# A change to a kernel

A Trainium2 kernel in raw Bass. Each change is traced through the code before it is run; then its result is given, and at the end why.

## The inputs

The reference program's inputs, by name, type and shape:

~~~text
x: float32 [3125, 64]
src: int32 [53125]
dst: int32 [53125]
edge_attr_64: float32 [53125, 64]
L0_gnn_W: float32 [64, 64]
L1_gnn_W_msg: float32 [2, 192, 128]
L1_gnn_b_msg: float32 [2, 128]
L1_gnn_W_ih: float32 [2, 128, 192]
L1_gnn_W_hh: float32 [2, 64, 192]
L1_gnn_b_ih: float32 [2, 192]
L1_gnn_b_hh: float32 [2, 192]
~~~

## The kernel

This version passes the check below. Parts that the changes do not touch are left out, as marked.

~~~python
from contextlib import ExitStack
import concourse.bass as bass
from concourse import mybir
N, H, E = 3125, 64, 53125
P = 125
NB = N // P
EC = E // P
GD, WIN = 5, 128
NG = N // GD
SD, SC = 25, 4
NS = N // SD
SWIN = SC * 128
XMAX2 = float(2 ** 30)
LO = 2048.0
EPS = 1e-5
TILE = 4 * P
NT = 7
UNITS = 3 + (NG + 3) // 4
ITS = 15
KW = 126
def blocks_of(t):
    return range(4 * t, min(4 * t + 4, NB))
class Chain:
    def __init__(self, eng, sem):
        self.eng, self.sem, self.n = eng, sem, 0
    def add(self, ins):
        self.n += 1
        ins.then_inc(self.sem, 1)
    def wait(self):
        self.eng.wait_ge(self.sem, self.n)
    def done(self, ins):
        self.add(ins)
        self.wait()
def build(nc, x, src, dst, e, w0, w_msg, b_msg, w_ih, w_hh, b_ih, b_hh, out):
    f32, f16, bf16, i32 = mybir.dt.float32, mybir.dt.float16, mybir.dt.bfloat16, mybir.dt.int32
    ALU, ACT = mybir.AluOpType, mybir.ActivationFunctionType
    ctx = ExitStack()
    with ctx:
        def sb(name, shape, dt=f32):
            return ctx.enter_context(nc.sbuf_tensor(name, shape, dt))
        def sem(name):
            return ctx.enter_context(nc.semaphore(name))
        big = sb("big", [128, (NB * N + 1) // 2])
        HE = sb("HE", [128, N])
        rdeg = sb("rdeg", [128, N])
        X0 = sb("X0", [128, NB, H])
        work = sb("work", [128, 7400])
        ident = sb("ident", [128, 128])
        onesb = sb("onesb", [128, 128], bf16)
        loscale = sb("loscale", [128, 1])
        eps_col = sb("eps_col", [128, 1])
        w0t = sb("w0t", [128, H])
        w_he = [sb(f"w_he{r}", [128, 4 * H]) for r in range(2)]
        w_ag = [sb(f"w_ag{r}", [128, 3 * H]) for r in range(2)]
        bias3 = [sb(f"bias3{r}", [3, 4 * H], bf16) for r in range(2)]
        flag = sb("flag", [1, 1], i32)
        A3 = big[:, :].bitcast(f16)[:, 0:NB * N].rearrange("p (s d) -> p s d", s=NB)
        def carve(base):
            at = [0]
            def take(n, dt=f32):
                words = n if dt in (f32, i32) else (n + 1) // 2
                piece = base[:, at[0]:at[0] + words]
                at[0] += words
                assert at[0] <= base.shape[1], at[0]
                return piece if dt == f32 else piece.bitcast(dt)[:, 0:n]
            return take
        take = carve(work)
        iota_k = take(128, bf16)
        iota_d = take(SD)
        lo2 = take(2 * NG, bf16).rearrange("p (g t) -> p g t", t=2)
        hi2 = take(2 * NG, bf16).rearrange("p (g t) -> p g t", t=2)
        ecode = take(SC * NS).rearrange("p (s c) -> p s c", c=SC)
        one_lo = [take(10 * 128, bf16).rearrange("p (g k) -> p g k", g=10) for _ in range(2)]
        one_hi = [take(10 * KW, bf16).rearrange("p (g k) -> p g k", g=10) for _ in range(2)]
# ... lines 75 to 77 left out
        take = carve(work)
        parts = [take(NB * 2 * H, f16).rearrange("p (b f) -> p b f", b=NB) for _ in range(2)]
        H1 = take(NB * H).rearrange("p (b f) -> p b f", b=NB)
        agg = [take(TILE) for _ in range(2)]
        rz = take(4 * 2 * H).rearrange("p (b f) -> p b f", b=4)
        cand = take(4 * H).rearrange("p (b f) -> p b f", b=4)
        rest = take(4 * H).rearrange("p (b f) -> p b f", b=4)
        bst = take(6 * 4).rearrange("p (b s) -> p b s", b=4)
        mv = take(2 * NB).rearrange("p (b s) -> p b s", b=NB)
        rstd = take(NB)
        take = carve(big)
        dst_i = take(EC + 1, i32)
        src_i = take(EC, i32)
        dst_f, src_f = take(EC + 1), take(EC)
        q5, hi_f, tmp_f, key = take(EC), take(EC), take(EC), take(EC)
        ones = take(128)
        thr = take(6)
        gbase = take(NG)
        sbase = take(NS)
        diag = take(128)
        cnt_row, row_f, ptr_f = take(6), take(6), take(6)
        row_i, ptr_i = take(6, i32), take(6, i32)
# ... lines 100 to 132 left out
        PS = ctx.enter_context(nc.psum_tensor("PS", [128, 8, 512], f32))
        def bank(b, cols=512, rows=128, n=1):
            return PS[0:rows, b, 0:cols] if n == 1 else PS[0:rows, b:b + n, 0:cols]
        one_eb = one_e.bitcast(bf16).rearrange("p s c (d t) -> p s c d t", t=2)
        W_LOADS = 16 * (2 + 2 * (4 + 2 * 3))
        key_dram = nc.dram_tensor("key_scratch", [E], f32).ap()
        h_dram = nc.dram_tensor("h_scratch", [N, H], f32).ap()
# ... lines 140 to 142 left out
        consts = sem("consts")
# ... lines 144 to 148 left out
        stats_ready, stats_sum, flag_ready = sem("stats_ready"), sem("stats_sum"), sem("flag_ready")
# ... lines 150 to 152 left out
        onee_ready = sem("onee_ready")
        unit_ready, unit_free = sem("unit_ready"), sem("unit_free")
        esum_ready, esum_free = sem("esum_ready"), sem("esum_free")
        e_in = [sem(f"e_in{i}") for i in range(8)]
        e_used = sem("e_used")
        estart_ready = sem("estart_ready")
        build_c = sem("build_c")
        parts_ready = sem("parts_ready")
        sweep_ready, agg_ready = sem("sweep_ready"), sem("agg_ready")
        gates_ready, gates_free = sem("gates_ready"), sem("gates_free")
        var_ready, std_ready = sem("var_ready"), sem("std_ready")
        rz_ready, cand_ready, tanh_ready = sem("rz_ready"), sem("cand_ready"), sem("tanh_ready")
        h_ready, rest_ready, rest_used = sem("h_ready"), sem("rest_ready"), sem("rest_used")
        ht_ready, he_ready = sem("ht_ready"), sem("he_ready")
        idx_ok, estage_in = sem("idx_ok"), sem("estage_in")
        cand_used, w0t_ready = sem("cand_used"), sem("w0t_ready")
        y_ready, out_done = sem("y_ready"), sem("out_done")
        gen_c, stage_in, gone_ready, gused = sem("gen_c"), sem("stage_in"), sem("gone_ready"), sem("gused")
        pass_zeroed, pass_done, sums_ready = sem("pass_zeroed"), sem("pass_done"), sem("sums_ready")
        gz_ready, hstore, idx_set, neg_ready = sem("gz_ready"), sem("hstore"), sem("idx_set"), sem("neg_ready")
        block = ctx.enter_context(nc.Block())
        @block.sync
        def _(sp):
            sp.dma_start(dst_i[0:P, 0:EC], dst.rearrange("(p c) -> p c", c=EC)).then_inc(dst_in, 16)
            sp.wait_ge(consts, 1)
            sp.dma_start(dst_i[0:P - 1, EC:EC + 1], dst[EC:E].rearrange("(p c) -> p c", c=EC)[:, 0:1],
                         allow_slow_non_contiguous=True).then_inc(dst_in, 16)
            sp.dma_start(src_i[0:P, :], src.rearrange("(p c) -> p c", c=EC)).then_inc(src_in, 16)
            sp.dma_start(X0[0:P, :, :], x.rearrange("(b p) f -> p b f", p=P)).then_inc(x_in, 16)
            sp.wait_ge(key_ready, 1)
            sp.dma_start(key_dram.rearrange("(p c) -> p c", c=EC), key[0:P, :]).then_inc(key_out, 16)
# ... lines 184 to 187 left out
            def usual():
                sp.wait_ge(estart_ready, 1)
                for s in range(8):
                    load_window(s, s)
                with sp.Fori(1, ITS) as it:
                    for s in range(8):
                        sp.wait_ge(e_used, it * 8 + (s - 7))
                        load_window(it * 8 + s, s)
                for s in range(5):
                    sp.wait_ge(e_used, ITS * 8 + s - 7)
                    load_window(ITS * 8 + s, s)
            def general():
                sp.wait_ge(gz_ready, 2)
                e3 = e.rearrange("(p c) f -> p c f", c=EC)
                with sp.Fori(0, EC) as c:
                    sp.wait_ge(gused, c + (EC + 1))
                    sp.dma_start(stage[0:P, H:2 * H], e3[:, bass.ds(c, 1), :].rearrange("p c f -> p (c f)")
                                 ).then_inc(estage_in, 16)
                for r, hbuf in ((1, X0), (2, H1)):
                    sp.wait_ge(h_ready, NT * r)
                    sp.dma_start(h_dram3, hbuf[0:P, :, :]).then_inc(hstore, 16)
                    sp.wait_ge(hstore, 16 * r)
            sp.wait_ge(flag_ready, 1)
            bad_inputs = sp.value_load(flag[0:1, 0:1], min_val=0, max_val=5)
            with sp.If(bad_inputs == 0):
# ... lines 213 to 215 left out
            sp.wait_ge(y_ready, 1)
            sp.dma_start(out3, H1[0:P, :, :]).then_inc(out_done, 16)
            sp.wait_ge(out_done, 16)
        @block.gpsimd
        def _(pool):
            pool.memset(dst_i[:, EC:EC + 1], N).then_inc(consts, 1)
            pool.memset(ones, 1.0).then_inc(consts, 1)
            pool.memset(onesb[:, :], 1.0).then_inc(consts, 1)
            pool.memset(ident[:, :], 0.0).then_inc(pool_c, 1)
            pool.wait_ge(pool_c, 1)
            pool.affine_select(out=ident[:, :], in_=ident[:, :], compare_op=ALU.not_equal, fill=1.0, base=0,
                               pattern=[[-1, 128]], channel_multiplier=1).then_inc(consts, 1)
            pool.iota(thr[:, 0:5], pattern=[[GD * P, 5]], base=0, channel_multiplier=GD,
                      allow_small_or_imprecise_dtypes=True).then_inc(consts, 1)
            pool.iota(thr[:, 5:6], pattern=[[0, 1]], base=0, channel_multiplier=SD,
                      allow_small_or_imprecise_dtypes=True).then_inc(consts, 1)
            pool.memset(stats, 0.0).then_inc(consts, 1)
            pool.memset(loscale[0:H, :], 1.0).then_inc(consts, 1)
            pool.wait_ge(consts, 8)
            pool.memset(loscale[H:128, :], 1.0 / LO).then_inc(consts, 1)
            pool.wait_ge(consts, 9)
            pool.memset(eps_col[:, :], EPS).then_inc(consts, 1)
            pool.iota(iota_k, pattern=[[1, 128]], base=0, channel_multiplier=0,
                      allow_small_or_imprecise_dtypes=True).then_inc(consts, 1)
            pool.iota(iota_d, pattern=[[1, SD]], base=0, channel_multiplier=0,
                      allow_small_or_imprecise_dtypes=True).then_inc(consts, 1)
            for j, total in enumerate((E, E, N, E - N, N * H)):
                pool.memset(bad[0:1, j:j + 1], float(total)).then_inc(consts, 1)
            pool.wait_ge(rows_ready, 1)
            dst_rows = dst.rearrange("(r c) -> r c", c=EC)
            for j in range(6):
                pool.indirect_dma_start(out=found_i[0:P, j, :], out_offset=None, in_=dst_rows,
                                        in_offset=bass.IndirectOffsetOnAxis(ap=row_i[0:P, j:j + 1], axis=0)
                                        ).then_inc(found, 16)
            pool.iota(gbase, pattern=[[P, NG]], base=0, channel_multiplier=0,
                      allow_small_or_imprecise_dtypes=True).then_inc(consts, 1)
            pool.iota(sbase, pattern=[[SD, NS]], base=0, channel_multiplier=0,
                      allow_small_or_imprecise_dtypes=True).then_inc(consts, 1)
            pool.wait_ge(ptrs_ready, 1)
            pool.wait_ge(key_out, 16)
# ... lines 256 to 263 left out
            def general():
                pool.iota(iota_n, pattern=[[1, N]], base=0, channel_multiplier=0,
                          allow_small_or_imprecise_dtypes=True).then_inc(gz_ready, 1)
                pool.memset(zero_st, 0.0).then_inc(pass_zeroed, 1)
                pool.memset(stage, 1.0).then_inc(pass_zeroed, 1)
                pool.wait_ge(gused, EC + 1)
                pool.memset(stage[:, 0:H], 0.0).then_inc(gz_ready, 1)
                pool.wait_ge(gused, 2 * EC + 1)
                pool.memset(stage[:, H:2 * H], 0.0).then_inc(gz_ready, 1)
                for r in range(3):
                    if r:
                        pool.wait_ge(hstore, 16 * r)
                    table = x if r == 0 else h_dram
                    with pool.Fori(0, EC) as c:
                        pool.wait_ge(gused, c + ((2 + r) * EC + 1))
                        pool.tensor_copy(idx_now[0:P, :], src_i[0:P, bass.ds(c, 1)]).then_inc(idx_set, 1)
                        pool.wait_ge(idx_set, c + (r * EC + 1))
                        pool.sem_inc(idx_ok, 1)
                        pool.indirect_dma_start(out=stage[0:P, 0:H], out_offset=None, in_=table,
                                                in_offset=bass.IndirectOffsetOnAxis(ap=idx_now[0:P, 0:1], axis=0)
                                                ).then_inc(stage_in, 16)
            pool.wait_ge(flag_ready, 1)
            bad_inputs = pool.value_load(flag[0:1, 0:1], min_val=0, max_val=5)
            with pool.If(bad_inputs == 0):
                pool.wait_ge(flag_ready, 1)
            with pool.Else():
                general()
        @block.vector
        def _(dve):
            ch = Chain(dve, dve_c)
            v = nc.vector
            MAGIC = 12582912.0
            dve.wait_ge(dst_in, 32)
            ch.done(v.tensor_copy(dst_f[0:P, :], dst_i[0:P, :]))
            dve.wait_ge(consts, 17)
            v.tensor_scalar(diag[0:P, 0:P], ident[0:P, 0:P], dst_f[0:P, 0:1], None, ALU.mult).then_inc(first_diag, 1)
            ch.done(v.tensor_scalar(q5[0:P, :], dst_f[0:P, 0:EC], 0.2, -0.4, ALU.mult, ALU.add))
            ch.done(v.tensor_scalar(q5[0:P, :], q5[0:P, :], MAGIC, -MAGIC, ALU.add, ALU.add))
            dve.wait_ge(first_row, 1)
            for j in range(6):
                ch.add(v.tensor_scalar(found_f[0:P, j, 0:P], bank(0, P, P), thr[0:P, j:j + 1], None, ALU.is_lt,
# ... lines 305 to 336 left out
            v.tensor_copy(estart_i[0:1, :], bank(3, NS, 1)).then_inc(estart_ready, 1)
            dve.wait_ge(ewin_in, 16)
            v.tensor_copy(ewin_f[0:P, :], ewin_i[0:P, :]).then_inc(ewin_ready, 1)
            dve.wait_ge(win_t, 1)
            ch.done(v.tensor_copy(key_i[:, 0:500], bank(0, 500)))
            ch.done(v.tensor_copy(key_i[:, 500:NG], bank(1, NG - 500)))
            dve.wait_ge(consts, 19)
            ch.done(v.tensor_scalar(lo_i, key_i, 127, None, ALU.bitwise_and))
            ch.done(v.tensor_scalar(hi_i, key_i, 7, None, ALU.logical_shift_right))
            v.tensor_copy(lo2, lo_i.unsqueeze(2).to_broadcast([128, NG, 2]))
            ch.done(v.tensor_tensor(hi_c, hi_i, gbase, ALU.subtract))
            v.tensor_copy(hi2, hi_c.unsqueeze(2).to_broadcast([128, NG, 2]))
            ch.done(v.tensor_scalar(ok_g, hi_c, 0.0, None, ALU.is_ge))
# ... lines 350 to 383 left out
            dve.wait_ge(w0t_ready, 1)
            v.tensor_scalar(w0t[:, :], bank(6, H), loscale[:, 0:1], None, ALU.mult).then_inc(w_done, 1)
            def build_step(it, ng, ns):
                dve.wait_ge(esum_ready, it + 1)
                for k in range(0, ns, 4):
                    m = min(4, ns - k)
                    v.tensor_tensor(one_e[:, k:k + m, :, :],
                                    ecode[:, bass.ds(it * 8 + k, m), :].unsqueeze(3).to_broadcast([128, m, SC, SD]),
                                    iota_d.unsqueeze(1).unsqueeze(1).to_broadcast([128, m, SC, SD]),
                                    ALU.is_equal).then_inc(onee_ready, 1)
                for h in range((ng + 9) // 10):
                    m = min(10, ng - 10 * h)
                    dve.wait_ge(unit_ready, it * 10 + (1, 3, 6, 8)[h])
                    for two, codes, w in ((one_lo[h % 2], lo2, 128), (one_hi[h % 2], hi2, KW)):
                        v.tensor_tensor(
                            two[:, 0:m, :].rearrange("p g (k t) -> p g k t", t=2),
                            codes[:, bass.ds(it * 40 + 10 * h, m), :].unsqueeze(2).to_broadcast([128, m, w // 2, 2]),
                            iota_k[:, 0:w].rearrange("p (k t) -> p k t", t=2).unsqueeze(1).to_broadcast([128, m, w // 2, 2]),
                            ALU.is_equal).then_inc(one_ready, 1)
                cols = bass.ds(it * 200, ns * SD)
                dve.wait_ge(esum_ready, it + 2)
                v.reciprocal(rdeg[:, cols], bank(6, ns * SD)).then_inc(build_c, 1)
                dve.wait_ge(build_c, it + 1)
                v.tensor_tensor(HE[H:128, cols], PS[H:128, 5, 0:ns * SD], rdeg[H:128, cols], ALU.mult
                                ).then_inc(esum_free, 1)
            def mean(T, t, gen):
                w = len(blocks_of(t)) * P
                if T >= 2:
                    dve.wait_ge(gates_ready, T - 1)
                if gen:
                    from_ = sums[:, TILE * t:TILE * t + w]
                else:
                    dve.wait_ge(sweep_ready, T + 1)
                    from_ = bank(T % 2, w)
                v.tensor_tensor(agg[T % 2][:, 0:w], from_, rdeg[:, TILE * t:TILE * t + w], ALU.mult
                                ).then_inc(agg_ready, 1)
            def moments(y, t):
                for i, b in enumerate(blocks_of(t)):
                    ch.add(v.bn_stats(bst[0:P, i, :], y[0:P, b, :]))
                ch.wait()
                for i, b in enumerate(blocks_of(t)):
                    ch.add(v.bn_aggr(mv[0:P, b, :], bst[0:P, i, :]))
                ch.wait()
            def normalize(y, blks):
                for b in blks:
                    ch.add(v.tensor_scalar(y[0:P, b, :], y[0:P, b, :], mv[0:P, b, 0:1], rstd[0:P, b:b + 1],
                                           ALU.subtract, ALU.mult))
                ch.wait()
            def hand_over(T, h, t, gen):
                blks = blocks_of(t)
                sl = slice(blks[0], blks[-1] + 1)
                if gen:
                    dve.sem_inc(h_ready, 1)
                    return
                p = parts[(T // NT + 1) % 2]
                v.tensor_copy(p[0:P, sl, 0:H], h[0:P, sl, :]).then_inc(h_ready, 1)
                dve.wait_ge(h_ready, T + 1)
                if T >= 1:
                    dve.wait_ge(rest_used, T)
                v.tensor_tensor(rest[0:P, 0:len(blks), :], h[0:P, sl, :], p[0:P, sl, 0:H], ALU.subtract
                                ).then_inc(rest_ready, 1)
            def gcn(t, gen):
                T, blks = t, blocks_of(t)
                n, sl = len(blks), slice(blks[0], blks[-1] + 1)
                mean(T, t, gen)
                dve.wait_ge(gates_ready, T + 1)
                ins = v.tensor_tensor(X0[0:P, sl, :], X0[0:P, sl, :],
                                      bank(2 + 2 * (T % 2), n * H, P).rearrange("p (b f) -> p b f", f=H), ALU.add)
                ins.then_inc(gates_free, 1)
                dve.wait_ge(gates_free, T + 1)
                moments(X0, t)
                v.tensor_copy(rstd[0:P, sl], mv[0:P, sl, 1]).then_inc(var_ready, 1)
                dve.wait_ge(std_ready, T + 1)
                ch.done(v.reciprocal(rstd[0:P, sl], rstd[0:P, sl]))
                normalize(X0, blks)
                hand_over(T, X0, t, gen)
            def gru(r, t, gen):
                T, blks = NT * (r + 1) + t, blocks_of(t)
                n, sl = len(blks), slice(blks[0], blks[-1] + 1)
                old = X0 if r == 0 else H1
                gates = bank(2 + 2 * (T % 2), 512, P, 2).rearrange("p a (b f) -> p (a b) f", b=2)
                mean(T, t, gen)
                dve.wait_ge(rz_ready, T - NT + 1)
                ch.done(v.tensor_tensor(cand[0:P, 0:n, :], rz[0:P, 0:n, 0:H], gates[:, 0:n, 3 * H:4 * H], ALU.mult))
                v.tensor_tensor(cand[0:P, 0:n, :], cand[0:P, 0:n, :], gates[:, 0:n, 2 * H:3 * H], ALU.add
                                ).then_inc(gates_free, 1)
                dve.wait_ge(tanh_ready, T - NT + 1)
                ch.done(v.tensor_tensor(H1[0:P, sl, :], old[0:P, sl, :], cand[0:P, 0:n, :], ALU.subtract))
                ch.done(v.tensor_tensor(H1[0:P, sl, :], H1[0:P, sl, :], rz[0:P, 0:n, H:2 * H], ALU.mult))
                v.tensor_tensor(H1[0:P, sl, :], H1[0:P, sl, :], cand[0:P, 0:n, :], ALU.add).then_inc(cand_used, 1)
                dve.wait_ge(cand_used, T - NT + 1)
                if r == 0:
                    hand_over(T, H1, t, gen)
                else:
                    ch.done(v.tensor_tensor(H1[0:P, sl, :], H1[0:P, sl, :], X0[0:P, sl, :], ALU.add))
                    moments(H1, t)
            def rounds(gen):
                for t in range(NT):
                    gcn(t, gen)
                for r in range(2):
                    if gen:
                        neg_h(r)
                        general_pass(3 + r)
                    for t in range(NT):
                        gru(r, t, gen)
                v.tensor_copy(rstd[0:P, :], mv[0:P, :, 1]).then_inc(var_ready, 1)
                dve.wait_ge(std_ready, NT + 1)
                ch.done(v.reciprocal(rstd[0:P, :], rstd[0:P, :]))
                normalize(H1, range(NB))
                dve.sem_inc(y_ready, 1)
            def usual():
                dve.sem_inc(esum_free, 1)
                with dve.Fori(0, ITS) as it:
                    build_step(it, 40, 8)
                build_step(ITS, 25, 5)
                dve.wait_ge(unit_ready, UNITS)
                ch.done(v.tensor_copy(parts[0][0:P, :, 0:H], X0[0:P, :, :]))
                ch.done(v.tensor_tensor(H1[0:P, :, :], X0[0:P, :, :], parts[0][0:P, :, 0:H], ALU.subtract))
                v.tensor_scalar(parts[0][0:P, :, H:2 * H], H1[0:P, :, :], LO, None, ALU.mult).then_inc(parts_ready, 1)
                rounds(False)
            def general_pass(q):
                with dve.Fori(0, EC) as c:
                    dve.wait_ge(gused, c + (q * EC + 1))
                    v.tensor_scalar(one_n[0:P, :], iota_n[0:P, :], dst_f[0:P, bass.ds(c, 1)], None, ALU.is_equal
                                    ).then_inc(gone_ready, 1)
                dve.wait_ge(pass_done, q + 1)
                for t in range(NT):
                    w = len(blocks_of(t)) * P
                    ch.add(v.tensor_copy(sums[:, TILE * t:TILE * t + w], bank(t, w)))
                ch.wait()
                dve.sem_inc(sums_ready, 1)
            def neg_h(r):
                dve.wait_ge(he_ready, NT * (r + 1))
                ch.done(v.tensor_tensor(hneg[0:H, :], maskm1[0:H, :], HE[0:H, :], ALU.mult))
                v.tensor_copy(hneg[H:H + 1, :], maskm1[H:H + 1, :]).then_inc(neg_ready, 1)
            def general():
                dve.wait_ge(gz_ready, 1)
                for r in range(2):
                    ch.done(v.tensor_copy(wg_l[r][:, 0:H], wmt[r][:, 0:H]))
                    v.tensor_copy(wg_l[r][:, H:H + 1], bm_in[r]).then_inc(gen_c, 1)
                for r in range(2):
                    dve.wait_ge(gen_c, 3 + r)
                    ch.done(v.tensor_copy(w_gen[r][0:H + 1, 0:3 * H], bank(r, 3 * H, H + 1)))
                    v.memset(w_gen[r][0:H + 1, 3 * H:4 * H], 0.0).then_inc(neg_ready, 1)
                general_pass(0)
                ch.done(v.tensor_scalar(maskm1, sums, 1.0, -1.0, ALU.min, ALU.add))
                ch.done(v.tensor_scalar(sums, sums, 1.0, None, ALU.max))
                ch.done(v.reciprocal(rdeg[:, :], sums))
                general_pass(1)
                ch.done(v.tensor_tensor(HE[H:128, :], sums[H:128, :], rdeg[H:128, :], ALU.mult))
                general_pass(2)
                rounds(True)
# ... lines 536 to 544 left out
        def _(act):
# ... lines 546 to 548 left out
            for r in range(2):
                act.dma_start(wm_in[r][0:H, :, :], w_msg[r].rearrange("(c p) k -> p c k", p=H)).then_inc(w_in, 16)
                act.dma_start(wi_in[r], w_ih[r]).then_inc(w_in, 16)
                act.dma_start(wh_in[r][0:H, :], w_hh[r]).then_inc(w_in, 16)
                act.dma_start(bm_in[r], b_msg[r].rearrange("(k o) -> k o", o=1)).then_inc(w_in, 16)
                for k in range(3):
                    act.dma_start(bi_in[r][k:k + 1, :], b_ih[r:r + 1, :]).then_inc(w_in, 16)
                    act.dma_start(bh_in[r][k:k + 1, :], b_hh[r:r + 1, :]).then_inc(w_in, 16)
            act.wait_ge(w_in, W_LOADS)
            for r in range(2):
                act.activation(bm3[r], bm_in[r].to_broadcast([128, 3]), ACT.Copy).then_inc(act_c, 1)
                act.wait_ge(wt_ready, r + 1)
                act.activation(wmt[r], bank(6 + r, 4 * H), ACT.Copy).then_inc(wt_copied, 1)
            def unit(it, u, n):
                act.wait_ge(unit_ready, it * 10 + (u + 4))
                act.activation(
                    A3[:, :, bass.ds(it * 200 + 20 * u, n * GD)].rearrange("p s (g d) -> p s g d", g=n),
                    bank(u % 5, n * P).rearrange("p (g s d) -> p s g d", g=n, d=GD), ACT.Copy
                ).then_inc(unit_free, 1)
            def rounds(gen):
                def hand_over(T, t):
                    blks = blocks_of(t)
                    n, w, sl = len(blks), len(blks) * P, slice(blks[0], blks[-1] + 1)
                    if not gen:
                        act.wait_ge(rest_ready, T + 1)
                        a.activation(parts[(T // NT + 1) % 2][0:P, sl, H:2 * H], rest[0:P, 0:n, :], ACT.Copy,
                                     scale=LO).then_inc(rest_used, 1)
                    act.wait_ge(ht_ready, T + 1)
                    a.activation(HE[0:H, TILE * t:TILE * t + w], bank(6, w, H), ACT.Copy).then_inc(he_ready, 1)
                for t in range(NT):
                    blks = blocks_of(t)
                    sl = slice(blks[0], blks[-1] + 1)
                    act.wait_ge(var_ready, t + 1)
                    a.activation(rstd[0:P, sl], rstd[0:P, sl], ACT.Sqrt, bias=eps_col[0:P, 0:1]).then_inc(std_ready, 1)
                    hand_over(t, t)
                for r in range(2):
                    for t in range(NT):
                        T, n = NT * (r + 1) + t, len(blocks_of(t))
                        gates = bank(2 + 2 * (T % 2), 512, P, 2).rearrange("p a (b f) -> p (a b) f", b=2)
                        act.wait_ge(gates_ready, T + 1)
                        if T > NT:
                            act.wait_ge(cand_used, T - NT)
                        a.activation(rz[0:P, 0:n, :], gates[:, 0:n, 0:2 * H], ACT.Sigmoid).then_inc(rz_ready, 1)
                        act.wait_ge(gates_free, T + 1)
                        a.activation(cand[0:P, 0:n, :], cand[0:P, 0:n, :], ACT.Tanh).then_inc(tanh_ready, 1)
                        if r == 0:
                            hand_over(T, t)
                act.wait_ge(var_ready, NT + 1)
                a.activation(rstd[0:P, :], rstd[0:P, :], ACT.Sqrt, bias=eps_col[0:P, 0:1]).then_inc(std_ready, 1)
            def usual():
                act.sem_inc(unit_free, 5)
                with act.Fori(0, ITS) as it:
                    for u in range(10):
                        unit(it, u, 4)
                for u in range(7):
                    unit(ITS, u, 4 if u < 6 else 1)
                rounds(False)
            act.wait_ge(flag_ready, 1)
            bad_inputs = act.value_load(flag[0:1, 0:1], min_val=0, max_val=5)
            with act.If(bad_inputs == 0):
                usual()
# ... lines 610 to 612 left out
        def _(pe):
            mm = nc.tensor.matmul
            pe.wait_ge(first_diag, 1)
            mm(bank(0, P, P), ones[0:P, 0:P], diag[0:P, 0:P], start=True, stop=True).then_inc(first_row, 1)
            pe.wait_ge(w_in, W_LOADS)
            for r in range(2):
# ... lines 619 to 643 left out
            def build_step(it, ng, ns):
                def adjacency(h):
                    m = min(10, ng - 10 * h)
                    pe.wait_ge(one_ready, it * 8 + (2 * h + 2))
                    for i in range(m):
                        g = 10 * h + i
                        u, k = g // 4, g % 4
                        if k == 0:
                            pe.wait_ge(unit_free, it * 10 + (u + 1))
                        ins = mm(bank(u % 5)[:, k * P:k * P + P], one_lo[h % 2][:, i, :], one_hi[h % 2][:, i, 0:P],
                                 start=True, stop=True)
                        if k == 3 or g == ng - 1:
                            ins.then_inc(unit_ready, 1)
                def edge_features(k):
                    m = min(4, ns - k)
                    pe.wait_ge(onee_ready, it * 2 + (k // 4 + 1))
                    for s in range(k, k + m):
                        pe.wait_ge(e_in[s], it * 16 + 16)
                        for c in range(SC):
                            ins = mm(PS[H:128, 5, s * SD:(s + 1) * SD], ering[:, s, c, :], one_e[:, s, c, :],
                                     start=(c == 0), stop=(c == SC - 1))
                        ins.then_inc(e_used, 1)
                halves = (ng + 9) // 10
                pe.wait_ge(esum_free, it + 1)
                adjacency(0)
                edge_features(0)
                adjacency(1)
                edge_features(4)
                for c in range(SC):
                    ins = mm(bank(6, ns * SD).rearrange("p (s d) -> p s d", d=SD), onesb[:, :],
                             one_eb[:, 0:ns, c, :, 1], start=(c == 0), stop=(c == SC - 1))
                ins.then_inc(esum_ready, 1)
                for h in range(2, halves):
                    adjacency(h)
            def sweep(T, t):
                w = len(blocks_of(t)) * P
                if t == 0:
                    if T == 0:
                        pe.wait_ge(parts_ready, 1)
                    else:
                        pe.wait_ge(h_ready, T)
                        pe.wait_ge(rest_used, T)
                if T >= 2:
                    pe.wait_ge(agg_ready, T - 1)
                p = parts[(T // NT) % 2]
                for s in range(NB):
                    ins = mm(bank(T % 2, w), p[0:P, s, :], A3[0:P, s, TILE * t:TILE * t + w],
                             start=(s == 0), stop=(s == NB - 1))
                ins.then_inc(sweep_ready, 1)
            def dense(T, t, gen):
                if T >= 2:
                    pe.wait_ge(gates_free, T - 1)
                pe.wait_ge(agg_ready, T + 1)
                r = T // NT - 1
                for i, b in enumerate(blocks_of(t)):
                    mean = agg[T % 2][:, i * P:(i + 1) * P]
                    own = HE[:, b * P:(b + 1) * P]
                    if r < 0:
                        ins = mm(PS[0:P, 2 + 2 * (T % 2), i * H:(i + 1) * H], mean, w0t[:, :], start=True, stop=True)
                        continue
                    at = 2 + 2 * (T % 2) + i // 2
                    lo = (i % 2) * 4 * H
                    mm(PS[0:P, at, lo:lo + 4 * H], own, w_he[r][:, :], start=True, stop=False)
                    mm(PS[0:P, at, lo:lo + 3 * H], mean, w_ag[r][:, :], start=False, stop=False)
                    if gen:
                        mm(PS[0:P, at, lo:lo + 4 * H], hneg[0:H + 1, b * P:(b + 1) * P], w_gen[r][0:H + 1, :],
                           start=False, stop=False)
                    ins = mm(PS[0:P, at, lo:lo + 4 * H], onesb[0:3, 0:P], bias3[r][0:3, :], start=False, stop=True)
                ins.then_inc(gates_ready, 1)
            def transposed(T, t, h):
                pe.wait_ge(h_ready, T + 1)
                if T >= 1:
                    pe.wait_ge(he_ready, T)
                for i, b in enumerate(blocks_of(t)):
                    ins = nc.tensor.transpose(bank(6, 512, H)[:, i * P:(i + 1) * P], h[0:P, b, :], ident[0:P, 0:P])
                ins.then_inc(ht_ready, 1)
            def rounds(gen):
                for rnd in range(3):
                    if gen:
                        general_pass(2 + rnd)
                    h = (X0, H1, None)[rnd]
                    if rnd:
                        pe.wait_ge(he_ready, NT * rnd)
                    if not gen:
                        sweep(NT * rnd, 0)
                    for t in range(NT):
                        T = NT * rnd + t
                        if not gen and t + 1 < NT:
                            sweep(T + 1, t + 1)
                        dense(T, t, gen)
                        if t and h is not None:
                            transposed(T - 1, t - 1, h)
                    if h is not None:
                        transposed(NT * rnd + NT - 1, NT - 1, h)
            def usual():
                pe.sem_inc(unit_ready, 3)
                pe.sem_inc(esum_ready, 1)
                with pe.Fori(0, ITS) as it:
                    build_step(it, 40, 8)
                build_step(ITS, 25, 5)
                pe.wait_ge(unit_free, 5 + UNITS - 3)
                pe.wait_ge(esum_free, ITS + 2)
                rounds(False)
            def general_pass(q):
                if q:
                    pe.wait_ge(sums_ready, q)
                if q > 2:
                    pe.wait_ge(he_ready, NT * (q - 2))
                    pe.wait_ge(gates_free, NT * (q - 2))
                    pe.wait_ge(neg_ready, 2 + q - 2)
                if q == 0:
                    pe.wait_ge(pass_zeroed, 2)
                tiles = [(t, len(blocks_of(t)) * P) for t in range(NT)]
                for t, w in tiles:
                    mm(bank(t, w), zero_st[0:P, :], iota_n[0:P, TILE * t:TILE * t + w], start=True, stop=False)
                with pe.Fori(0, EC) as c:
                    pe.wait_ge(gone_ready, c + (q * EC + 1))
                    if q == 1:
                        pe.wait_ge(estage_in, c * 16 + 16)
                    if q >= 2:
                        pe.wait_ge(stage_in, c * 16 + ((q - 2) * EC + 1) * 16)
                    for t, w in tiles:
                        ins = mm(bank(t, w), stage[0:P, :], one_n[0:P, TILE * t:TILE * t + w], start=False, stop=False)
                    ins.then_inc(gused, 1)
                for t, w in tiles:
                    ins = mm(bank(t, w), zero_st[0:P, :], iota_n[0:P, TILE * t:TILE * t + w], start=False, stop=True)
                ins.then_inc(pass_done, 1)
            def general():
                pe.wait_ge(gen_c, 2)
                for r in range(2):
                    mm(bank(r, 3 * H, H + 1), wg_l[r], wi_in[r], start=True, stop=True).then_inc(gen_c, 1)
                pe.wait_ge(neg_ready, 2)
                pe.wait_ge(gz_ready, 1)
                pe.sem_inc(gused, 1)
                general_pass(0)
                general_pass(1)
                rounds(True)
# ... lines 781 to 787 left out
_INS = ["x", "src", "dst", "edge_attr_64", "L0_gnn_W", "L1_gnn_W_msg", "L1_gnn_b_msg", "L1_gnn_W_ih", "L1_gnn_W_hh",
        "L1_gnn_b_ih", "L1_gnn_b_hh"]
def kernel(**inputs):
# ... lines 791 to 795 left out
    for name in _INS:
        a = np.ascontiguousarray(inputs[name])
        arrays[f"in_{name}"] = a
        args.append(nc.dram_tensor(f"in_{name}", a.shape, mybir.dt.from_np(a.dtype), kind="ExternalInput").ap())
    out = nc.dram_tensor("out_0", (N, H), mybir.dt.float32, kind="ExternalOutput").ap()
# ... lines 801 to 804 left out
~~~

## The check

Each version is built for the chip and then run in the instruction-level simulator with its race detector on. The run must end, and the outputs must be finite and agree with the reference within bounds. A version can fail by a data race, a semaphore race, a deadlock, NaN or inf, wrong values, a read of memory that it has not written, or a refusal by the build. The simulator fills memory that was never written with NaN and refuses most reads of bytes that still belong to an earlier tile.

## Change 1, to the kernel above

~~~diff
--- before.py
+++ after.py
@@ -46,6 +46,7 @@
         X0 = sb("X0", [128, NB, H])
         work = sb("work", [128, 7400])
         ident = sb("ident", [128, 128])
+        ones = sb("ones", [128, 128])
         onesb = sb("onesb", [128, 128], bf16)
         loscale = sb("loscale", [128, 1])
         eps_col = sb("eps_col", [128, 1])
@@ -85,12 +86,13 @@
         bst = take(6 * 4).rearrange("p (b s) -> p b s", b=4)
         mv = take(2 * NB).rearrange("p (b s) -> p b s", b=NB)
         rstd = take(NB)
+        rnode = take(NB)
+        rdiag = rz.rearrange("p b f -> p (b f)")[:, 0:TILE].rearrange("p (b c) -> p b c", c=P)
         take = carve(big)
         dst_i = take(EC + 1, i32)
         src_i = take(EC, i32)
         dst_f, src_f = take(EC + 1), take(EC)
         q5, hi_f, tmp_f, key = take(EC), take(EC), take(EC), take(EC)
-        ones = take(128)
         thr = take(6)
         gbase = take(NG)
         sbase = take(NS)
@@ -156,7 +158,6 @@
         e_in = [sem(f"e_in{i}") for i in range(8)]
         e_used = sem("e_used")
         estart_ready = sem("estart_ready")
-        build_c = sem("build_c")
         parts_ready = sem("parts_ready")
         sweep_ready, agg_ready = sem("sweep_ready"), sem("agg_ready")
         gates_ready, gates_free = sem("gates_ready"), sem("gates_free")
@@ -164,6 +165,8 @@
         rz_ready, cand_ready, tanh_ready = sem("rz_ready"), sem("cand_ready"), sem("tanh_ready")
         h_ready, rest_ready, rest_used = sem("h_ready"), sem("rest_ready"), sem("rest_used")
         ht_ready, he_ready = sem("ht_ready"), sem("he_ready")
+        esum_copied, deg_ready, rdiag_ready = sem("esum_copied"), sem("deg_ready"), sem("rdiag_ready")
+        spread_ready, rdeg_ready, emean_ready = sem("spread_ready"), sem("rdeg_ready"), sem("emean_ready")
         idx_ok, estage_in = sem("idx_ok"), sem("estage_in")
         cand_used, w0t_ready = sem("cand_used"), sem("w0t_ready")
         y_ready, out_done = sem("y_ready"), sem("out_done")
@@ -219,7 +222,7 @@
         @block.gpsimd
         def _(pool):
             pool.memset(dst_i[:, EC:EC + 1], N).then_inc(consts, 1)
-            pool.memset(ones, 1.0).then_inc(consts, 1)
+            pool.memset(ones[:, :], 1.0).then_inc(consts, 1)
             pool.memset(onesb[:, :], 1.0).then_inc(consts, 1)
             pool.memset(ident[:, :], 0.0).then_inc(pool_c, 1)
             pool.wait_ge(pool_c, 1)
@@ -239,6 +242,8 @@
                       allow_small_or_imprecise_dtypes=True).then_inc(consts, 1)
             pool.iota(iota_d, pattern=[[1, SD]], base=0, channel_multiplier=0,
                       allow_small_or_imprecise_dtypes=True).then_inc(consts, 1)
+            for two in one_lo:
+                pool.memset(two[:, :, KW:128], 0.0).then_inc(consts, 1)
             for j, total in enumerate((E, E, N, E - N, N * H)):
                 pool.memset(bad[0:1, j:j + 1], float(total)).then_inc(consts, 1)
             pool.wait_ge(rows_ready, 1)
@@ -285,7 +290,11 @@
             pool.wait_ge(flag_ready, 1)
             bad_inputs = pool.value_load(flag[0:1, 0:1], min_val=0, max_val=5)
             with pool.If(bad_inputs == 0):
-                pool.wait_ge(flag_ready, 1)
+                for t in range(NT):
+                    cols = slice(TILE * t, TILE * t + len(blocks_of(t)) * P)
+                    pool.wait_ge(rdeg_ready, t + 1)
+                    nc.gpsimd.tensor_tensor(HE[H:128, cols], HE[H:128, cols], rdeg[H:128, cols], ALU.mult
+                                            ).then_inc(emean_ready, 1)
             with pool.Else():
                 general()
         @block.vector
@@ -295,7 +304,7 @@
             MAGIC = 12582912.0
             dve.wait_ge(dst_in, 32)
             ch.done(v.tensor_copy(dst_f[0:P, :], dst_i[0:P, :]))
-            dve.wait_ge(consts, 17)
+            dve.wait_ge(consts, 19)
             v.tensor_scalar(diag[0:P, 0:P], ident[0:P, 0:P], dst_f[0:P, 0:1], None, ALU.mult).then_inc(first_diag, 1)
             ch.done(v.tensor_scalar(q5[0:P, :], dst_f[0:P, 0:EC], 0.2, -0.4, ALU.mult, ALU.add))
             ch.done(v.tensor_scalar(q5[0:P, :], q5[0:P, :], MAGIC, -MAGIC, ALU.add, ALU.add))
@@ -340,7 +349,7 @@
             dve.wait_ge(win_t, 1)
             ch.done(v.tensor_copy(key_i[:, 0:500], bank(0, 500)))
             ch.done(v.tensor_copy(key_i[:, 500:NG], bank(1, NG - 500)))
-            dve.wait_ge(consts, 19)
+            dve.wait_ge(consts, 21)
             ch.done(v.tensor_scalar(lo_i, key_i, 127, None, ALU.bitwise_and))
             ch.done(v.tensor_scalar(hi_i, key_i, 7, None, ALU.logical_shift_right))
             v.tensor_copy(lo2, lo_i.unsqueeze(2).to_broadcast([128, NG, 2]))
@@ -394,19 +403,22 @@
                 for h in range((ng + 9) // 10):
                     m = min(10, ng - 10 * h)
                     dve.wait_ge(unit_ready, it * 10 + (1, 3, 6, 8)[h])
-                    for two, codes, w in ((one_lo[h % 2], lo2, 128), (one_hi[h % 2], hi2, KW)):
+                    for two, codes in ((one_lo[h % 2], lo2), (one_hi[h % 2], hi2)):
                         v.tensor_tensor(
-                            two[:, 0:m, :].rearrange("p g (k t) -> p g k t", t=2),
-                            codes[:, bass.ds(it * 40 + 10 * h, m), :].unsqueeze(2).to_broadcast([128, m, w // 2, 2]),
-                            iota_k[:, 0:w].rearrange("p (k t) -> p k t", t=2).unsqueeze(1).to_broadcast([128, m, w // 2, 2]),
+                            two[:, 0:m, 0:KW].rearrange("p g (k t) -> p g k t", t=2),
+                            codes[:, bass.ds(it * 40 + 10 * h, m), :].unsqueeze(2).to_broadcast([128, m, KW // 2, 2]),
+                            iota_k[:, 0:KW].rearrange("p (k t) -> p k t", t=2).unsqueeze(1).to_broadcast([128, m, KW // 2, 2]),
                             ALU.is_equal).then_inc(one_ready, 1)
-                cols = bass.ds(it * 200, ns * SD)
-                dve.wait_ge(esum_ready, it + 2)
-                v.reciprocal(rdeg[:, cols], bank(6, ns * SD)).then_inc(build_c, 1)
-                dve.wait_ge(build_c, it + 1)
-                v.tensor_tensor(HE[H:128, cols], PS[H:128, 5, 0:ns * SD], rdeg[H:128, cols], ALU.mult
-                                ).then_inc(esum_free, 1)
+            def spread(t):
+                blks = blocks_of(t)
+                if t:
+                    dve.wait_ge(spread_ready, t)
+                v.tensor_tensor(rdiag[0:P, 0:len(blks), :], ident[0:P, 0:P].unsqueeze(1).to_broadcast([P, len(blks), P]),
+                                rnode[0:P, blks[0]:blks[-1] + 1].unsqueeze(2).to_broadcast([P, len(blks), P]),
+                                ALU.mult).then_inc(rdiag_ready, 1)
             def mean(T, t, gen):
+                if T < NT and not gen:
+                    dve.wait_ge(rdeg_ready, t + 1)
                 w = len(blocks_of(t)) * P
                 if T >= 2:
                     dve.wait_ge(gates_ready, T - 1)
@@ -445,11 +457,10 @@
             def gcn(t, gen):
                 T, blks = t, blocks_of(t)
                 n, sl = len(blks), slice(blks[0], blks[-1] + 1)
-                mean(T, t, gen)
                 dve.wait_ge(gates_ready, T + 1)
-                ins = v.tensor_tensor(X0[0:P, sl, :], X0[0:P, sl, :],
-                                      bank(2 + 2 * (T % 2), n * H, P).rearrange("p (b f) -> p b f", f=H), ALU.add)
-                ins.then_inc(gates_free, 1)
+                v.tensor_tensor(X0[0:P, sl, :], X0[0:P, sl, :],
+                                bank(2 + 2 * (T % 2), n * H, P).rearrange("p (b f) -> p b f", f=H), ALU.add
+                                ).then_inc(gates_free, 1)
                 dve.wait_ge(gates_free, T + 1)
                 moments(X0, t)
                 v.tensor_copy(rstd[0:P, sl], mv[0:P, sl, 1]).then_inc(var_ready, 1)
@@ -462,7 +473,6 @@
                 n, sl = len(blks), slice(blks[0], blks[-1] + 1)
                 old = X0 if r == 0 else H1
                 gates = bank(2 + 2 * (T % 2), 512, P, 2).rearrange("p a (b f) -> p (a b) f", b=2)
-                mean(T, t, gen)
                 dve.wait_ge(rz_ready, T - NT + 1)
                 ch.done(v.tensor_tensor(cand[0:P, 0:n, :], rz[0:P, 0:n, 0:H], gates[:, 0:n, 3 * H:4 * H], ALU.mult))
                 v.tensor_tensor(cand[0:P, 0:n, :], cand[0:P, 0:n, :], gates[:, 0:n, 2 * H:3 * H], ALU.add
@@ -478,25 +488,30 @@
                     ch.done(v.tensor_tensor(H1[0:P, sl, :], H1[0:P, sl, :], X0[0:P, sl, :], ALU.add))
                     moments(H1, t)
             def rounds(gen):
-                for t in range(NT):
-                    gcn(t, gen)
-                for r in range(2):
-                    if gen:
-                        neg_h(r)
-                        general_pass(3 + r)
+                for rnd in range(3):
+                    if gen and rnd:
+                        neg_h(rnd - 1)
+                        general_pass(2 + rnd)
                     for t in range(NT):
-                        gru(r, t, gen)
+                        if rnd == 0 and not gen:
+                            spread(t)
+                        mean(NT * rnd + t, t, gen)
+                        if rnd == 0:
+                            gcn(t, gen)
+                        else:
+                            gru(rnd - 1, t, gen)
                 v.tensor_copy(rstd[0:P, :], mv[0:P, :, 1]).then_inc(var_ready, 1)
                 dve.wait_ge(std_ready, NT + 1)
                 ch.done(v.reciprocal(rstd[0:P, :], rstd[0:P, :]))
                 normalize(H1, range(NB))
                 dve.sem_inc(y_ready, 1)
             def usual():
-                dve.sem_inc(esum_free, 1)
                 with dve.Fori(0, ITS) as it:
                     build_step(it, 40, 8)
                 build_step(ITS, 25, 5)
                 dve.wait_ge(unit_ready, UNITS)
+                dve.wait_ge(deg_ready, 1)
+                ch.done(v.reciprocal(rnode[0:P, :], bank(7, NB, P)))
                 ch.done(v.tensor_copy(parts[0][0:P, :, 0:H], X0[0:P, :, :]))
                 ch.done(v.tensor_tensor(H1[0:P, :, :], X0[0:P, :, :], parts[0][0:P, :, 0:H], ALU.subtract))
                 v.tensor_scalar(parts[0][0:P, :, H:2 * H], H1[0:P, :, :], LO, None, ALU.mult).then_inc(parts_ready, 1)
@@ -565,7 +580,16 @@
                     A3[:, :, bass.ds(it * 200 + 20 * u, n * GD)].rearrange("p s (g d) -> p s g d", g=n),
                     bank(u % 5, n * P).rearrange("p (g s d) -> p s g d", g=n, d=GD), ACT.Copy
                 ).then_inc(unit_free, 1)
+            def edge_sums(it, ns):
+                cols = bass.ds(it * 200, ns * SD)
+                act.wait_ge(esum_ready, it + 2)
+                act.activation(HE[H:128, cols], PS[H:128, 5, 0:ns * SD], ACT.Copy).then_inc(esum_copied, 1)
+                act.activation(rdeg[0:1, cols], PS[0:1, 6, 0:ns * SD], ACT.Copy).then_inc(esum_free, 1)
             def rounds(gen):
+                def spread(t):
+                    w = len(blocks_of(t)) * P
+                    act.wait_ge(spread_ready, t + 1)
+                    a.activation(rdeg[:, TILE * t:TILE * t + w], bank(7, w), ACT.Copy).then_inc(rdeg_ready, 1)
                 def hand_over(T, t):
                     blks = blocks_of(t)
                     n, w, sl = len(blks), len(blks) * P, slice(blks[0], blks[-1] + 1)
@@ -575,9 +599,13 @@
                                      scale=LO).then_inc(rest_used, 1)
                     act.wait_ge(ht_ready, T + 1)
                     a.activation(HE[0:H, TILE * t:TILE * t + w], bank(6, w, H), ACT.Copy).then_inc(he_ready, 1)
+                if not gen:
+                    spread(0)
                 for t in range(NT):
                     blks = blocks_of(t)
                     sl = slice(blks[0], blks[-1] + 1)
+                    if not gen and t + 1 < NT:
+                        spread(t + 1)
                     act.wait_ge(var_ready, t + 1)
                     a.activation(rstd[0:P, sl], rstd[0:P, sl], ACT.Sqrt, bias=eps_col[0:P, 0:1]).then_inc(std_ready, 1)
                     hand_over(t, t)
@@ -597,10 +625,17 @@
                 a.activation(rstd[0:P, :], rstd[0:P, :], ACT.Sqrt, bias=eps_col[0:P, 0:1]).then_inc(std_ready, 1)
             def usual():
                 act.sem_inc(unit_free, 5)
+                act.sem_inc(esum_free, 1)
                 with act.Fori(0, ITS) as it:
-                    for u in range(10):
+                    for u in range(5):
                         unit(it, u, 4)
-                for u in range(7):
+                    edge_sums(it, 8)
+                    for u in range(5, 10):
+                        unit(it, u, 4)
+                for u in range(5):
+                    unit(ITS, u, 4)
+                edge_sums(ITS, 5)
+                for u in range(5, 7):
                     unit(ITS, u, 4 if u < 6 else 1)
                 rounds(False)
             act.wait_ge(flag_ready, 1)
@@ -675,26 +710,35 @@
                 ins.then_inc(esum_ready, 1)
                 for h in range(2, halves):
                     adjacency(h)
-            def sweep(T, t):
+            def sweep(T, t, first, last):
                 w = len(blocks_of(t)) * P
-                if t == 0:
-                    if T == 0:
-                        pe.wait_ge(parts_ready, 1)
-                    else:
-                        pe.wait_ge(h_ready, T)
-                        pe.wait_ge(rest_used, T)
-                if T >= 2:
+                if first == 0 and T >= 2:
                     pe.wait_ge(agg_ready, T - 1)
                 p = parts[(T // NT) % 2]
-                for s in range(NB):
+                for s in range(first, last):
+                    if t == 0 and T and s % 4 == 0:
+                        pe.wait_ge(h_ready, T - NT + s // 4 + 1)
+                        pe.wait_ge(rest_used, T - NT + s // 4 + 1)
                     ins = mm(bank(T % 2, w), p[0:P, s, :], A3[0:P, s, TILE * t:TILE * t + w],
                              start=(s == 0), stop=(s == NB - 1))
-                ins.then_inc(sweep_ready, 1)
+                if last == NB:
+                    ins.then_inc(sweep_ready, 1)
+            def spread(t):
+                w = len(blocks_of(t)) * P
+                pe.wait_ge(rdiag_ready, t + 1)
+                if t:
+                    pe.wait_ge(rdeg_ready, t)
+                mm(bank(7, w), ones[0:P, :], rdiag[0:P, 0:w // P, :].rearrange("p b c -> p (b c)"),
+                   start=True, stop=True).then_inc(spread_ready, 1)
             def dense(T, t, gen):
                 if T >= 2:
                     pe.wait_ge(gates_free, T - 1)
                 pe.wait_ge(agg_ready, T + 1)
                 r = T // NT - 1
+                if r >= 0:
+                    pe.wait_ge(he_ready, NT * r + t + 1)
+                if r == 0 and not gen:
+                    pe.wait_ge(emean_ready, t + 1)
                 for i, b in enumerate(blocks_of(t)):
                     mean = agg[T % 2][:, i * P:(i + 1) * P]
                     own = HE[:, b * P:(b + 1) * P]
@@ -718,31 +762,40 @@
                     ins = nc.tensor.transpose(bank(6, 512, H)[:, i * P:(i + 1) * P], h[0:P, b, :], ident[0:P, 0:P])
                 ins.then_inc(ht_ready, 1)
             def rounds(gen):
+                hs = (X0, H1)
+                if gen:
+                    for rnd in range(3):
+                        general_pass(2 + rnd)
+                        for t in range(NT):
+                            dense(NT * rnd + t, t, gen)
+                            if rnd < 2:
+                                transposed(NT * rnd + t, t, hs[rnd])
+                    return
+                pe.wait_ge(parts_ready, 1)
                 for rnd in range(3):
-                    if gen:
-                        general_pass(2 + rnd)
-                    h = (X0, H1, None)[rnd]
-                    if rnd:
-                        pe.wait_ge(he_ready, NT * rnd)
-                    if not gen:
-                        sweep(NT * rnd, 0)
                     for t in range(NT):
                         T = NT * rnd + t
-                        if not gen and t + 1 < NT:
-                            sweep(T + 1, t + 1)
-                        dense(T, t, gen)
-                        if t and h is not None:
-                            transposed(T - 1, t - 1, h)
-                    if h is not None:
-                        transposed(NT * rnd + NT - 1, NT - 1, h)
+                        sweep(T, t, 0, 10)
+                        if T > 1 and T - 2 < 2 * NT:
+                            transposed(T - 2, (T - 2) % NT, hs[(T - 2) // NT])
+                        if rnd == 0:
+                            spread(t)
+                        if T:
+                            dense(T - 1, (T - 1) % NT, gen)
+                        sweep(T, t, 10, NB)
+                dense(3 * NT - 1, NT - 1, gen)
             def usual():
                 pe.sem_inc(unit_ready, 3)
                 pe.sem_inc(esum_ready, 1)
                 with pe.Fori(0, ITS) as it:
                     build_step(it, 40, 8)
                 build_step(ITS, 25, 5)
+                pe.wait_ge(esum_free, ITS + 2)
+                for b in range(NB):
+                    ins = mm(bank(7)[0:P, b:b + 1], rdeg[0:1, b * P:(b + 1) * P], ones[0:1, 0:1], start=True, stop=True)
+                ins.then_inc(deg_ready, 1)
                 pe.wait_ge(unit_free, 5 + UNITS - 3)
-                pe.wait_ge(esum_free, ITS + 2)
+                pe.wait_ge(esum_copied, ITS + 1)
                 rounds(False)
             def general_pass(q):
                 if q:
~~~

### Trace

1. The diff, hunk by hunk.
- `ones` becomes its own 128x128 fp32 tensor and leaves `big`. `rnode` (25 words) is carved in `work`, and `rdiag` aliases `rz`.
- `build_c` goes. Six semaphores arrive: esum_copied, deg_ready, rdiag_ready, spread_ready, rdeg_ready, emean_ready.
- GpSimd: memsets of `one_lo` columns 126:128 (two `consts` increments), and seven multiplies on `HE[H:128]`.
- Vector: `consts` waits 17→19 and 19→21. One-hots are 126 wide for both. The edge mean leaves `build_step`. `spread(t)` is added, `mean` moves into `rounds`, and `rnode` comes from bank 7.
- Scalar: `edge_sums` (banks 5, 6) and `spread` (bank 7 to `rdeg`).
- TensorE: `sweep` is split at s=10, `spread` and 25 degree matmuls go to bank 7, `dense` gets new waits, and the round order is new.

2. Space. `big` is 39063 words = 156252 B, and the two 3125-word tensors add 25000. `X0` is 6400, `work` 29600, `ident` 512, `onesb` 256, the two columns 8, `w0t` 256, `w_he` 2048, `w_ag` 1536, `bias3` 1024, `flag` 4. That is 222896 B, and `ones` makes 223408. Physical size is 229376 B, 5968 B above that before any reserve. The passing total is already above the about 208 KiB that remains after the descriptor carve-out, so that reserve is evidently not taken in full here. Likely no refusal follows from 512 B more.

3. `consts`. The order is dst_i 1, ones 2, onesb 3, affine 4, thr 5 and 6, stats 7, loscale 8 and 9, eps 10, iota_k 11, iota_d 12, the new memsets 13 and 14, bad 15 to 19, gbase 20, sbase 21. The waits 19 and 21 match these counts. Columns 126 and 127 of `one_lo` become zero before use, and only rows 0:125 of `A3` are read, so the width change closes.

4. Does `work` collide? In the second layout parts end at word 3200, H1 at 4800, agg at 5800, rz at 6312, cand 6568, rest 6824, bst 6848, mv 6898, rstd 6923, rnode 6948. The limit is 7400. In the first layout this area probably holds the edge ring (its carve is left out). `rnode` is written after `dve.wait_ge(deg_ready, 1)`. That increment sits on a matmul after every build matmul, and the Trainium skill says matmuls complete in program order. The edge-ring reads are therefore over.

5. Build counts. `esum_free` starts at 1 by Scalar. PE at it=0 waits 1, at it=1 waits 2, and at ITS waits 16. After the last `edge_sums` it is 17 = ITS+2. `edge_sums(it)` waits `esum_ready` it+2: 2 at first, 17 at the end, against 1+16 increments. It stands after unit 4, and PE issues the sum after `adjacency(1)`, which ends unit 4. Unit 5 then needs `unit_free` it*10+6, met by unit 0. No cycle arises here. Bank 5 is read by the first activation and signalled free by the second; Scalar is strict FIFO, so that order holds.

6. Degree values. Row 0 of `rdeg` is filled over 15*200+125 = 3125 columns. The 25 matmuls use K=1, M=125, N=1 into bank 7 columns 0 to 24. Each sets start, and clearing bits leaves earlier columns' data. `ones` transposed times `rdiag` then yields, in every partition, 1/degree of node b*125+c. The values are right.

7. Does the new round order make progress? PE, usual path:
`sweep(T, t, 0, 10)`, then `if rnd == 0: spread(t)`, then `if T: dense(T - 1, ...)`, then `sweep(T, t, 10, NB)`.
Vector: `spread(t)`, `mean(NT * rnd + t, t, gen)`, `gcn(t, gen)`, in one loop over t.

 T=0: Vector's `spread(0)` raises `rdiag_ready` to 1. PE waits 1, writes bank 7, and `spread_ready` is 1. Scalar copies to `rdeg`, so `rdeg_ready` is 1. PE skips `dense` and finishes its sweep, making `sweep_ready` 1. Vector's `mean(0)` passes its `rdeg_ready` wait of 1 and raises `agg_ready` to 1.

 Vector now enters `gcn(0)`, whose first instruction is `dve.wait_ge(gates_ready, T + 1)`, that is 1. `gates_ready` is raised only at the end of `dense`, so it needs `dense(0)`.

 PE at T=1 runs `sweep(1, 1, 0, 10)` with no wait. It then enters `spread(1)`: `pe.wait_ge(rdiag_ready, t + 1)`, that is 2. `dense(0)` comes after this in PE's stream.

8. Can anything else raise `rdiag_ready` to 2? It is new, and its only increment is in Vector's `spread`. `spread(1)` is the first call of Vector's trip t=1, after all of `gcn(0)`. Could `gates_ready` reach 1 otherwise? The printed code raises it only in `dense`. An earlier increment would have let the old `gcn(0)` read bank 2 before its result. Each engine's wait blocks its own later instructions, so Vector holds for `dense(0)` while PE holds for Vector's `spread(1)`. The cycle is closed on every schedule.

9. The others: Scalar passes `spread(0)` and stops in `spread(1)` at `spread_ready` 2. GpSimd finishes t=0 and stops at `rdeg_ready` 2. SP stops at `y_ready`. None of them can raise either semaphore.

10. Remaining places. `rdiag` over `rz`: the first Sigmoid follows `dense(7)`, later on PE than `spread(6)`. GpSimd works on rows 64:128 of `HE`, both operands in SBUF, while Scalar's `HE` copies in rounds touch 0:64; `dense` waits `emean_ready`. `sweep` at T=7 waits `h_ready` s//4+1, up to 7. The general path has no `spread` and keeps its order: mean, dense, then transpose.

11. Weighing. Build, space and build-phase synchronisation close, and no race is met earlier. On the usual path, the one taken for inputs with flag zero, the wait cycle of step 7 stops the run in the first round. The residual doubt is only whether the inputs take the general path, or an unseen increment. The forecast is a deadlock.

Verdict before the run: it deadlocks (chance of passing: 3 in 100).

### Result

The version deadlocked.

~~~text
DeadlockException: Deadlock detected!
simulate(): machine quiescent with 35 timeline(s) still parked — deadlock:
  core 0 I-2338: parked on SemWait { wait: SyncWait { sync_type: semaphore, id: 161, ant_name: Some("spread_ready"), wait_mode: sem_ge_imm, wait_value: Some(2), wait_reg: None }, receive_overhead_ns: 8 }
  core 0 I-2943: parked on SemWait { wait: SyncWait { sync_type: semaphore, id: 160, ant_name: Some("rdiag_ready"), wait_mode: sem_ge_imm, wait_value: Some(2), wait_reg: None }, receive_overhead_ns: 12 }
  core 0 I-475: parked on SemWait { wait: SyncWait { sync_type: semaphore, id: 168, ant_name: Some("y_ready"), wait_mode: sem_ge_imm, wait_value: Some(1), wait_reg: None }, receive_overhead_ns: 0 }
[cut]
~~~

## Trying a fix

Step 7 found it. `rdiag_ready` parked at 2 is TensorE in `spread(1)`, ahead of `dense(0)`; `spread_ready` parked at 2 is a follower, as is `y_ready` at 1. Of the 35 parked timelines the cut message shows three. Vector must build each diagonal before the preceding `gcn`.

~~~diff
--- before.py
+++ after.py
@@ -489,4 +489,6 @@
                     moments(H1, t)
             def rounds(gen):
+                if not gen:
+                    spread(0)
                 for rnd in range(3):
                     if gen and rnd:
@@ -494,7 +496,7 @@
                         general_pass(2 + rnd)
                     for t in range(NT):
-                        if rnd == 0 and not gen:
-                            spread(t)
                         mean(NT * rnd + t, t, gen)
+                        if rnd == 0 and not gen and t + 1 < NT:
+                            spread(t + 1)
                         if rnd == 0:
                             gcn(t, gen)
~~~

Vector raises `rdiag_ready` to t+2 before `gcn(t)` waits, so TensorE passes `spread(t + 1)` and reaches `dense(t)`. Scalar's early `spread(t + 1)` passes too. `mean(t)` has waited for `rdeg_ready` t+1, so the previous `rdiag` read is over, and there are still seven increments. The later rounds count through by hand. The remaining risk is a hazard that the early stop hid, such as the split sweep or the GpSimd multiply; it looks small. Chance of passing: 86 in 100.

The patched version passed the check.

The run confirms that the cycle is gone and that the usual path matches the reference; it was not run on a chip and says nothing of the general path. The patch cures the fault, and gives up no part of the change. The try's "must build each diagonal before the preceding `gcn`" is too strong: TensorE could issue `dense` before `spread`, if Scalar's `spread(t + 1)` also moved behind the `Sqrt` of tile t.

## Why change 1 failed

The deciding rule comes from the code: each stream stops at its own wait, and here each needed increment lies behind the other's wait. Before the change `rdeg` was finished in `build_step`, so TensorE's `dense` waited only for `gates_free` and `agg_ready`, and Vector's `mean` raised the latter ahead of the `gates_ready` wait in `gcn`. The Trainium skill's page on debugging hangs lists an unsatisfiable set of semaphore waits as a cause of hangs, so a chip would hang too (not run).

The trace in hindsight. The forecast was right. Step 7 decided it, and step 8 closed it by finding no other increment of `rdiag_ready`. Step 10 needs a limit: mean, dense, then transpose holds within one tile of the general path, but TensorE's stream there did change. `transposed(T - 1, ...)` used to follow `dense(T, ...)`, and now each tile's `transposed` follows its own `dense` directly. The runs did not take that path.

The recounts agree: 223408 B, 5968 B under the physical size before any reserve, `consts` at 19 and 21, `esum_free` at 17, `rnode` ending at word 6948. Step 9's GpSimd park is not in the printed part of the message.

Step 4 leaned on a left-out carve ("probably holds the edge ring"), and step 2 inferred the allocator's limit from the passing total. The result settles step 11's doubt: the simulated inputs took the usual path, since Scalar's `spread_ready` wait is reached only there. The patched version passed, so the check found no second fault behind the cycle on that path.

To carry over. When a change makes one engine issue tile t+1's producer ahead of tile t's consumer, write both engines' streams side by side until their waits repeat from tile to tile (here two tiles already show the cycle). Check that no awaited increment sits behind a wait that needs work which the waiting engine issues only after its own wait.
